# Attention phase's tail carried into the finishing phase: one shared block, reused on-chip memory, explicit waits for the hand-over

A Trainium2 kernel in raw Bass, reviewed for correctness before it was run.

## The reference

~~~python
import numpy as np
import jax
import jax.numpy as jnp
def _softmax(x, axis=-1):
    return jax.nn.softmax(x, axis=axis)
def _gelu(x):
    return jax.nn.gelu(x, approximate=True)
def _silu(x):
    return jax.nn.silu(x)
def _sigmoid(x):
    return jax.nn.sigmoid(x)
def _layernorm(x, axis=-1, eps=1e-05):
    m = jnp.mean(x, axis=axis, keepdims=True)
    v = jnp.var(x, axis=axis, keepdims=True)
    return (x - m) / jnp.sqrt(v + eps)
def _scatter_add(tgt, idx, src, axis=0):
    return tgt.at[idx].add(src)
def _segment_sum(src, seg, n):
    return jax.ops.segment_sum(src, seg, n)
kernel_name = 'mk_decoder_preln_d1_seqx_r2_e0172c'
def setup_inputs(seed: int=0):
    np.random.seed(seed)
    _w = jnp.asarray
    def _rec_inputs():
        import jax
        import jax.numpy as jnp
        _rk = jax.random.key(seed)
        x = 4.136e-05 + 0.9999 * jax.random.normal(jax.random.fold_in(_rk, 1), (2, 2048, 512), jnp.float32)
        _lenS = 2048 - jax.random.randint(jax.random.fold_in(_rk, 7), (2,), 0, max(1, 2048 // 4) + 1, jnp.int32)
        _lenS2 = 77 - jax.random.randint(jax.random.fold_in(_rk, 8), (2,), 0, max(1, 77 // 4) + 1, jnp.int32)
        _ctx_2048P = jax.random.normal(jax.random.fold_in(_rk, 11), (2, 16, 1024), jnp.float32)
        _ctx_2048c = jax.random.dirichlet(jax.random.fold_in(_rk, 511), 0.3 * jnp.ones((16,), jnp.float32), (2, 77))
        _ctx_2048t = jnp.einsum('bsk,bkd->bsd', _ctx_2048c, _ctx_2048P)
        _ctx_2048t = _ctx_2048t * jax.lax.rsqrt(jnp.mean(jnp.square(_ctx_2048t)) + 1e-12) * 0.953939
        ctx_2048 = -0.000392918 + 0.999932 * (_ctx_2048t + 0.3 * jax.random.normal(jax.random.fold_in(_rk, 611), (2, 77, 1024), jnp.float32))
        _validS = jnp.arange(2048)[None, :] < _lenS[:, None]
        _validS2 = jnp.arange(77)[None, :] < _lenS2[:, None]
        _causal = jnp.tril(jnp.ones((2048, 2048), dtype=bool))
        mask_BxS2_ik0 = jnp.where(jnp.broadcast_to(_validS2[:, :], (2, 77)), 0, 1).astype(jnp.int32)
        return (x, ctx_2048, mask_BxS2_ik0)
    x, ctx_2048, mask_BxS2_ik0 = _rec_inputs()
    def _L0_attn_setup():
        import jax, jax.numpy as jnp
        import numpy as np
        NUM_HEADS = 16
        def _heads(t, B, L, nh, hd):
            return t.reshape(B, L, nh, hd).transpose(0, 2, 1, 3)
        def _attention(q, k, v, bias):
            hd = q.shape[-1]
            scores = jnp.einsum('bhqd,bhkd->bhqk', q, k) / jnp.sqrt(jnp.float32(hd))
            if bias is not None:
                scores = scores + bias[None, None]
            attn = jax.nn.softmax(scores, axis=-1)
            return jnp.einsum('bhqk,bhkd->bhqd', attn, v)
        key = jax.random.key(seed)
        ks = jax.random.split(key, 5)
        B, L, H = (4, 512, 512)
        s = 0.02
        return {'x': jax.random.normal(ks[0], (B, L, H), jnp.float32), 'Wq': jax.random.normal(ks[1], (H, H), jnp.float32) * s, 'Wkv_short': jax.random.normal(ks[2], (H, 2 * H), jnp.float32) * s, 'Wkv_long': jax.random.normal(ks[3], (H, 2 * H), jnp.float32) * s, 'Wo': jax.random.normal(ks[4], (H, H), jnp.float32) * s, 'mix_weight': jnp.float32(0.5), 'decay_factor': jnp.float32(0.95)}
    _L0_attn_all = _L0_attn_setup()
    _L0_attn_in = {k: v for k, v in _L0_attn_all.items() if k in ('Wq', 'Wkv_short', 'Wkv_long', 'Wo', 'mix_weight', 'decay_factor')}
    del _L0_attn_all
    def _L0_xattn_setup():
        import jax, jax.numpy as jnp
        import numpy as np
        UNITS = 512
        NUM_HEADS = 8
        def _split_heads(x, n):
            B, S, D = x.shape
            return x.reshape(B, S, n, D // n).transpose(0, 2, 1, 3)
        key = jax.random.key(seed)
        k1, k2, k3 = jax.random.split(key, 3)
        B, S = (8, 512)
        memory = jax.random.normal(k1, (B, S, 2 * UNITS), dtype=jnp.float32)
        query = jax.random.normal(k2, (B, S, UNITS), dtype=jnp.float32)
        seq_mask = jax.random.randint(k3, (B, S), 0, 2, dtype=jnp.int32)
        b = jnp.zeros((1,), dtype=jnp.float32)
        return {'memory': memory, 'query': query, 'seq_mask': seq_mask, 'b': b}
    _L0_xattn_all = _L0_xattn_setup()
    _L0_xattn_in = {k: v for k, v in _L0_xattn_all.items() if k in ('b',)}
    del _L0_xattn_all
    def _L0_ffn_setup():
        import jax, jax.numpy as jnp
        import numpy as np
        BLOCK = 16
        _GRID = jnp.array([0.0, 0.5, 1.0, 1.5, 2.0, 3.0, 4.0, 6.0], dtype=jnp.float32)
        _MID = jnp.array([0.25, 0.75, 1.25, 1.75, 2.5, 3.5, 5.0], dtype=jnp.float32)
        def fp4_quant_dequant(x):
            shape = x.shape
            xb = x.reshape(shape[:-1] + (shape[-1] // BLOCK, BLOCK))
            scale = jnp.max(jnp.abs(xb), axis=-1, keepdims=True) / 6.0
            scale = jnp.maximum(scale, jnp.float32(1e-12))
            xn = xb / scale
            idx = jnp.searchsorted(_MID, jnp.abs(xn))
            q = _GRID[idx] * jnp.sign(xn) * scale
            return q.reshape(shape)
        def fp4_linear(x, w):
            xq = fp4_quant_dequant(x)
            wq = fp4_quant_dequant(w)
            return jnp.einsum('bsk,nk->bsn', xq, wq)
        key = jax.random.key(seed)
        k1, k2, k3, k4 = jax.random.split(key, 4)
        H, I = (512, 1408)
        x = jax.random.normal(k1, (4, 2048, H), dtype=jnp.float32)
        w_gate = jax.random.normal(k2, (I, H), dtype=jnp.float32) * 0.02
        w_up = jax.random.normal(k3, (I, H), dtype=jnp.float32) * 0.02
        w_down = jax.random.normal(k4, (H, I), dtype=jnp.float32) * 0.02
        return {'x': x, 'w_gate': w_gate, 'w_up': w_up, 'w_down': w_down}
    _L0_ffn_all = _L0_ffn_setup()
    _L0_ffn_in = {k: v for k, v in _L0_ffn_all.items() if k in ('w_gate', 'w_up', 'w_down')}
    del _L0_ffn_all
    return {'x': x, 'ctx_2048': ctx_2048, 'mask_BxS2_ik0': mask_BxS2_ik0, 'L0_attn_Wq': _L0_attn_in['Wq'], 'L0_attn_Wkv_short': _L0_attn_in['Wkv_short'], 'L0_attn_Wkv_long': _L0_attn_in['Wkv_long'], 'L0_attn_Wo': _L0_attn_in['Wo'], 'L0_attn_mix_weight': _L0_attn_in['mix_weight'], 'L0_attn_decay_factor': _L0_attn_in['decay_factor'], 'L0_xattn_b': _L0_xattn_in['b'], 'L0_ffn_w_gate': _L0_ffn_in['w_gate'], 'L0_ffn_w_up': _L0_ffn_in['w_up'], 'L0_ffn_w_down': _L0_ffn_in['w_down']}
def reference(x, ctx_2048, mask_BxS2_ik0, L0_attn_Wq, L0_attn_Wkv_short, L0_attn_Wkv_long, L0_attn_Wo, L0_attn_mix_weight, L0_attn_decay_factor, L0_xattn_b, L0_ffn_w_gate, L0_ffn_w_up, L0_ffn_w_down):
    import jax
    import jax.numpy as jnp
    def _L0_attn_ref(x, Wq, Wkv_short, Wkv_long, Wo, mix_weight, decay_factor):
        import jax, jax.numpy as jnp
        import numpy as np
        NUM_HEADS = 16
        def _heads(t, B, L, nh, hd):
            return t.reshape(B, L, nh, hd).transpose(0, 2, 1, 3)
        def _attention(q, k, v, bias):
            hd = q.shape[-1]
            scores = jnp.einsum('bhqd,bhkd->bhqk', q, k) / jnp.sqrt(jnp.float32(hd))
            if bias is not None:
                scores = scores + bias[None, None]
            attn = jax.nn.softmax(scores, axis=-1)
            return jnp.einsum('bhqk,bhkd->bhqd', attn, v)
        B, L, H = x.shape
        nh = NUM_HEADS
        hd = H // nh
        q = _heads(x @ Wq, B, L, nh, hd)
        kv_s = x @ Wkv_short
        k_s = _heads(kv_s[..., :H], B, L, nh, hd)
        v_s = _heads(kv_s[..., H:], B, L, nh, hd)
        pos = jnp.arange(L, dtype=jnp.float32)
        decay_bias = -jnp.abs(pos[None, :] - pos[:, None]) * (1.0 - decay_factor)
        out_short = _attention(q, k_s, v_s, decay_bias)
        kv_l = x @ Wkv_long
        k_l = _heads(kv_l[..., :H], B, L, nh, hd)
        v_l = _heads(kv_l[..., H:], B, L, nh, hd)
        out_long = _attention(q, k_l, v_l, None)
        alpha = jax.nn.sigmoid(mix_weight)
        out = alpha * out_short + (1.0 - alpha) * out_long
        out = out.transpose(0, 2, 1, 3).reshape(B, L, H)
        return out @ Wo
    def _L0_xattn_ref(memory, query, seq_mask, b):
        import jax, jax.numpy as jnp
        import numpy as np
        UNITS = 512
        NUM_HEADS = 8
        def _split_heads(x, n):
            B, S, D = x.shape
            return x.reshape(B, S, n, D // n).transpose(0, 2, 1, 3)
        H = NUM_HEADS
        depth = UNITS // H
        Q = _split_heads(query, H) * depth ** (-0.5)
        k_mem, v_mem = jnp.split(memory, 2, axis=2)
        K = _split_heads(k_mem, H)
        V = _split_heads(v_mem, H)
        logits = jnp.einsum('bhqd,bhkd->bhqk', Q, K) + b[0]
        mask = seq_mask.astype(jnp.float32)[:, None, None, :]
        logits = logits + -1e+30 * (1.0 - mask)
        weights = jax.nn.softmax(logits, axis=-1)
        out = jnp.einsum('bhqk,bhkd->bhqd', weights, V)
        B, _, S, _ = out.shape
        return out.transpose(0, 2, 1, 3).reshape(B, S, UNITS)
    def _L0_ffn_ref(x, w_gate, w_up, w_down):
        import jax, jax.numpy as jnp
        import numpy as np
        BLOCK = 16
        _GRID = jnp.array([0.0, 0.5, 1.0, 1.5, 2.0, 3.0, 4.0, 6.0], dtype=jnp.float32)
        _MID = jnp.array([0.25, 0.75, 1.25, 1.75, 2.5, 3.5, 5.0], dtype=jnp.float32)
        def fp4_quant_dequant(x):
            shape = x.shape
            xb = x.reshape(shape[:-1] + (shape[-1] // BLOCK, BLOCK))
            scale = jnp.max(jnp.abs(xb), axis=-1, keepdims=True) / 6.0
            scale = jnp.maximum(scale, jnp.float32(1e-12))
            xn = xb / scale
            idx = jnp.searchsorted(_MID, jnp.abs(xn))
            q = _GRID[idx] * jnp.sign(xn) * scale
            return q.reshape(shape)
        def fp4_linear(x, w):
            xq = fp4_quant_dequant(x)
            wq = fp4_quant_dequant(w)
            return jnp.einsum('bsk,nk->bsn', xq, wq)
        gate = fp4_linear(x, w_gate)
        y = fp4_linear(x, w_up)
        h = jax.nn.silu(gate) * y
        return fp4_linear(h, w_down)
    x = x + _L0_attn_ref(_layernorm(x, axis=-1), L0_attn_Wq, L0_attn_Wkv_short, L0_attn_Wkv_long, L0_attn_Wo, L0_attn_mix_weight, L0_attn_decay_factor)
    x = x + _L0_xattn_ref(ctx_2048, _layernorm(x, axis=-1), mask_BxS2_ik0, L0_xattn_b)
    x = x + _L0_ffn_ref(_layernorm(x, axis=-1), L0_ffn_w_gate, L0_ffn_w_up, L0_ffn_w_down)
    return x
_drawn_inputs = setup_inputs
def setup_inputs(seed=0):
    import zlib
    import numpy as np
    out = dict(_drawn_inputs(seed))
    spreads = {}
    factors = {'L0_attn_Wq': 8.0,
     'L0_attn_Wkv_short': 3.875,
     'L0_attn_Wkv_long': 8.0,
     'L0_attn_Wo': 3.903}
    for name, (base, spread) in spreads.items():
        noise = np.random.default_rng([zlib.crc32(name.encode()), seed]).standard_normal(out[name].shape)
        drawn = base * np.exp(spread * noise) if base else spread * noise
        out[name] = jnp.asarray(drawn.astype(out[name].dtype))
    for name, factor in factors.items():
        out[name] = (out[name] * factor).astype(out[name].dtype)
    return out
~~~

## The kernel before

This version passed the check below.

Parts that the change does not touch are left out, as marked.

~~~python
from contextlib import ExitStack
import concourse.bass as bass
from concourse import mybir
F32 = mybir.dt.float32
F16 = mybir.dt.float16
I32 = mybir.dt.int32
U32 = mybir.dt.uint32
ALU = mybir.AluOpType
ACT = mybir.ActivationFunctionType
AX = mybir.AxisListType
P = 128
B, L, H = 2, 2048, 512
NH, HD = 16, 32
KT = H // P
BANK = 512
EPS = 1e-5
class Rises:
    def __init__(self, sem, per_pass, step=1, credit=0):
        self.sem, self.per_pass, self.step, self.credit = sem, per_pass, step, credit
    def at(self, n, k):
        return n * (self.per_pass * self.step) + (self.credit * self.per_pass + k) * self.step
    def before(self, n, k):
        return self.at(n, k) - self.per_pass * self.step
def wait_apart(eng, rises, value, passed):
    eng.wait_ge(rises.sem, value)
    eng.sem_inc(passed, 1)
def give_credit(pool, counts):
    for s in counts:
        if s.credit:
            pool.sem_inc(s.sem, s.credit * s.per_pass * s.step)
FF = 1408
FT = FF // P
FP4 = 16
ROUNDER = 1.5 * 2.0 ** 22
EXPONENT = 0x7F800000
SHADE = 1.0 - 2.0 ** -24
# ... lines 37 to 66 left out
PENDING = {}
def prepare(nc, mix_weight, decay_factor, gates, kinkA, kinkB, pos_scr, first_loads):
    kept = ExitStack()
    pos16 = kept.enter_context(nc.sbuf_tensor("pos_parts", [P, 8, L // P], F16))
    PENDING["positions"] = kept, pos16, pos_scr
    with ExitStack() as ctx:
        sb = lambda name, shape, dt: ctx.enter_context(nc.sbuf_tensor(name, shape, dt))
        sem = lambda name: ctx.enter_context(nc.semaphore(name))
# ... lines 75 to 124 left out
GROUP = 512
NG = L // GROUP
TG = GROUP // P
QKT = 3 * H // P
VT = 2 * TG
JOBS = 3
EXTRA = FT - B * NG
DOWN_TILES = (6, FT - 6)
JOB_WIDE = max(H, max(DOWN_TILES) * P)
JOB_AT = ((0, 3, 6, 9, 12, 14), (0, 3, 7, 12, 14, 16), (0, 3, 7))
JOB_TURNED = ((4, 7, 10, 13, 16, 18), (5, 8, 11, 15, 17, 19), (5, 8, 11))
MEASURE, NORM = 5, 9
UPSCALE = 64.0
PRODUCTS = ((0, 0), (0, 1), (1, 0))
def group_of(x, n):
    return x[bass.ds(n, 1), :, :].rearrange("o (t p) d -> p (o t) d", p=P)
def project(nc, x, w, weights, xg, x_in, qk_scr, v_scr, w_gate, w_up, w_down, wgu, wd_scr):
    kept, pos16, pos_scr = PENDING["positions"]
    with kept, ExitStack() as ctx:
        sb = lambda name, shape, dt: ctx.enter_context(nc.sbuf_tensor(name, shape, dt))
        ps = lambda name, shape, dt: ctx.enter_context(nc.psum_tensor(name, shape, dt))
        sem = lambda name: ctx.enter_context(nc.semaphore(name))
# ... lines 147 to 185 left out
        v_stored = [Rises(nc.alloc_semaphore(f"p_v_stored{i}"), 1, 16, credit=1) for i in range(2)]
# ... lines 187 to 206 left out
        def turned_to(kind, row, width, part):
            if kind == 2:
                return down_T[:, part, 0:width // P, :]
            return f16_parts(wgu[:, :, :, :])[:, 0:KT, kind, part, bass.ds(row * P, P)]
        def over_groups(eng, group):
            with nc.Fori(0, B * NG // 2 - 1, engines=[eng.engine], hint_back_edge=True) as m:
                for u in range(2):
                    group(m * 2 + u, u, 2)
            for u in range(2):
                group(B * NG - 2 + u, u, 1 - u)
        def bank_free(eng, n, j):
            k = j - 4
            if k < 0:
                t, a = divmod(k + VT, 2)
                s = (vs_done, vl_done)[a]
                eng.wait_ge(s.sem, s.before(n, t + 1))
            elif k < QKT:
                eng.wait_ge(lo_done.sem, lo_done.at(n, k + 1))
            else:
                t, a = divmod(k - QKT, 2)
                s = (vs_done, vl_done)[a]
                eng.wait_ge(s.sem, s.at(n, t + 1))
        @block.sync
        def _(sp):
# ... lines 231 to 252 left out
            def group(n, u, left):
# ... lines 254 to 256 left out
                for m in range(QKT):
                    sp.wait_ge(lo_done.sem, lo_done.at(n, m + 1))
                    sp.dma_start(qk_scr[m // KT, bass.ds(n // NG, 1), (m % KT) * P:(m % KT + 1) * P, :,
                                        bass.ds(n % NG, 1), :].rearrange("o p two u n -> (o p) (two u) n"),
                                 parts[:, m % 4, :, :]).then_inc(stored[m % 4].sem, 16)
                    after_product(n, u, left, m)
                for m in range(QKT, QKT + VT):
# ... lines 264 to 271 left out
            for s in stored:
                sp.wait_ge(s.sem, s.at(B * NG - 1, s.per_pass))
            sp.wait_ge(down_stored.sem, down_stored.at(B * NG - 1, 2))
        @block.gpsimd
# ... lines 276 to 358 left out
        def _(act):
# ... lines 360 to 375 left out
            def group(n, u, left):
                for m in range(QKT):
# ... lines 378 to 380 left out
                    s = stored[m % 4]
                    act.wait_ge(s.sem, s.at(n, m // 4) if m >= 4 else s.before(n, s.per_pass))
                    nc.scalar.activation(parts[:, m % 4, 0, :], mm[:, m % 4, :], ACT.Copy,
                                         scale=(scale if m < KT else 1.0) / UPSCALE).then_inc(hi_done.sem, 1)
# ... lines 385 to 459 left out
KB = L // P
NQ = L // BANK
CHUNKS = KB * NQ
UNITS = 4
PASSES = B * NH // 2
PBUF = 8
TURN = 7
PARTS3 = 3 * HD
NPOS = 6
MROW = PARTS3 + NPOS
ASTEPS = 10
TURN_MAX = 10
INVERT = 5
WEIGH = 10
MIX = 11
BY_POOL = (0, 1, 3, 5, 7, 9, 11, 13, 14)
BY_DMA = ((2, 6, 10), (4, 8, 12, 15))
ADDS = len(BY_POOL) - 1
POURS = [len(blocks) for blocks in BY_DMA]
COUNT_POURED = (14, KB + 3)
COUNT_ADDED = KB + 1
TAKE_SUMS = 5
def adds_until(kb):
    return max(1, BY_POOL.index(kb))
def chunks_of(i):
    k = (i - ASTEPS) % KB * NQ
    return (1 if i < ASTEPS else 2), list(range(k, k + NQ))
EARLY = (KB - ASTEPS) * NQ
def attend(nc, qk_scr, v_scr, gates, kinkA, kinkB, pos_scr, attn_scr):
    with ExitStack() as ctx:
        sb = lambda name, shape, dt: ctx.enter_context(nc.sbuf_tensor(name, shape, dt))
        ps = lambda name, shape, dt: ctx.enter_context(nc.psum_tensor(name, shape, dt))
        sem = lambda name: ctx.enter_context(nc.semaphore(name))
        q_op = [sb(f"q_operand{w}", [P, L], F16) for w in range(UNITS)]
        q_up = [sb(f"q_operand_above{w}", [P, L], F16) if w % 2 == 0 else None for w in range(UNITS)]
        k_op = [sb(f"k_operand{w}", [P, L], F16) for w in range(UNITS)]
        v_op = sb("v_operand", [P, UNITS, KB, HD], F32)
        ones = sb("ones", [P, HD], F32)
        probs = sb("probs_T", [P, PBUF, L], F32)
        added_sum = sb("probs_added", [P, 2, L], F32)
        poured_sum = [sb(f"probs_poured{i}", [P, L], F32) for i in range(2)]
        rowmax = sb("rowmax_parts", [P, 2, KB, NQ], F32)
        negmax = sb("negmax", [P, 2, KB], F32)
        maxT = sb("negmax_T", [KB, 2, P], F16)
# ... lines 504 to 526 left out
        roundm = Rises(sem("a_max_rounded"), UNITS)
        scoredB = Rises(sem("a_scored_kq"), UNITS * CHUNKS)
        expd = Rises(sem("a_exp"), UNITS * CHUNKS, credit=1)
        summed = Rises(sem("a_pv"), UNITS * KB, credit=1)
        added = Rises(sem("a_added"), UNITS * ADDS, credit=1)
        poured = [Rises(sem(f"a_poured{i}"), UNITS * POURS[i], 16) for i in range(2)]
        counted = Rises(sem("a_counted"), UNITS, credit=1)
        counted_poured = [Rises(sem(f"a_counted_poured{i}"), UNITS, credit=1) for i in range(2)]
        taken = Rises(sem("a_o_taken"), UNITS, credit=1)
        sums_out = Rises(sem("a_sums_out"), UNITS, credit=1)
        inverted = Rises(sem("a_inverted"), UNITS * NQ)
        weighed = Rises(sem("a_weighed"), UNITS, credit=1)
        mixed = Rises(sem("a_mixed"), 2)
        stored = [Rises(sem(f"a_stored{p}"), NQ, 16, credit=1) for p in range(2)]
        block = ctx.enter_context(nc.Block())
        def after(w, n, last, steps=1):
            return (w + steps, n) if w + steps < UNITS else None if last else (w + steps - UNITS, n + 1)
        def unit_before(w, n, first):
            return (w - 1, n) if w > 0 else None if first else (UNITS - 1, n - 1)
        def load_positions(eng, w):
            one, minus_one = (pos_scr[r:r + 1, :].to_broadcast([3, L]) for r in (6, 7))
            for dst, src in ((k_op[w], (one, pos_scr[0:3, :], pos_scr[6:7, :])), (q_op[w], (pos_scr[3:6, :], one)),
                             (q_up[w], (pos_scr[0:3, :], minus_one))):
                for third, part in enumerate(src):
                    row = PARTS3 + 3 * third
                    eng.dma_start(dst[row:min(row + 3, MROW + third // 2), :], part).then_inc(rows[w // 2], 16)
        def v_was_written(eng):
            for s in v_written:
                eng.wait_ge(s.sem, s.at(B * NG - 1, 1))
        @block.sync
        def _(sp):
            def load(w, n):
# ... lines 559 to 569 left out
                if not isinstance(n, int) or n > 0:
                    sp.wait_ge(summed.sem, summed.before(n, (w + 1) * KB))
                if w == 0 and isinstance(n, int) and n == 0:
                    v_was_written(sp)
                sp.dma_start(v_op[:, w, :, :], v_scr[a, bass.ds(head, 1), :, :, :].rearrange("o p k d -> p (o k) d"))\
                    .then_inc(s, 16)
            def place_max(w, n):
                sp.wait_ge(roundm.sem, roundm.at(n, w + 1))
                for dst in (q_op[w], q_up[w]) if w % 2 == 0 else (q_op[w],):
                    sp.dma_start(dst[MROW:MROW + 1, :], maxT[:, w % 2, :]).then_inc(maxrow[w].sem, 16)
            def store(p, n):
                sp.wait_ge(mixed.sem, mixed.at(n, p + 1))
                for qt in range(NQ):
                    dst = attn_scr[bass.ds(n * 2 + p, 1), :, qt * BANK:(qt + 1) * BANK]
                    sp.dma_start(dst.rearrange("o d q -> (o d) q"), o_mix[qt * HD:(qt + 1) * HD, p, :])\
                        .then_inc(stored[p].sem, 16)
            load(0, 0)
            load_positions(sp, 2)
# ... lines 588 to 594 left out
            def one_pass(n, first, last):
                for w in range(UNITS):
                    if after(w, n, last):
                        place_max(*after(w, n, last))
                    if w == 0 and not first:
                        store(1, n - 1)
                    if w == 2:
                        store(0, n)
                    if not last:
                        sp.wait_ge(scoredB.sem, scoredB.at(n, (w + 1) * CHUNKS))
                        load(w, n + 1)
            one_pass(0, True, False)
            with nc.Fori(0, (PASSES - 2) // TURN, engines=[sp.engine], hint_back_edge=True) as m:
                for i in range(TURN):
                    one_pass(m * TURN + (i + 1), False, False)
            one_pass(PASSES - 1, False, True)
            store(1, PASSES - 1)
            for s in stored:
                sp.wait_ge(s.sem, s.at(PASSES - 1, s.per_pass))
        @block.gpsimd
        def _(pool):
            give_credit(pool, [maxed, expd, summed, added, counted, taken, sums_out, weighed] + counted_poured + stored)
            nc.gpsimd.memset(ones[:, :], 1.0).then_inc(consts, 1)
            nc.gpsimd.memset(ident[:, :], 0.0).then_inc(chain, 1)
            pool.wait_ge(chain, 1)
            nc.gpsimd.affine_select(out=ident[:, :], in_=ident[:, :], compare_op=ALU.not_equal, fill=1.0, base=0,
                                    pattern=[[-1, P]], channel_multiplier=1).then_inc(chain, 1)
            pool.wait_ge(chain, 2)
# ... lines 623 to 628 left out
            def add(w, n, b):
                total = added_sum[:, w % 2, :]
                wait_apart(pool, expd, expd.at(n, (w * KB + b + 1) * NQ), passed)
                if b == 1:
                    first = probs[:, 0, :]
                    wait_apart(pool, counted, counted.at(n, w - 1), passed)
                else:
                    first = total
                    wait_apart(pool, added, added.at(n, w * ADDS + adds_until(b) - 1), passed)
                nc.gpsimd.tensor_tensor(total, first, probs[:, b % PBUF, :], ALU.add).then_inc(added.sem, 1)
            def pour(w, n, b, c):
                i = BY_DMA[c].index(b)
                wait_apart(pool, expd, expd.at(n, (w * KB + b + 1) * NQ), passed)
                if i == 0:
                    wait_apart(pool, counted_poured[c], counted_poured[c].at(n, w), passed)
                    nc.gpsimd.dma_start(poured_sum[c][:, :], probs[:, b % PBUF, :]).then_inc(poured[c].sem, 16)
                else:
                    wait_apart(pool, poured[c], poured[c].at(n, w * POURS[c] + i), passed)
                    nc.gpsimd.dma_start(poured_sum[c][:, :], probs[:, b % PBUF, :], accum_op=ALU.add)\
                        .then_inc(poured[c].sem, 16)
            def one_pass(n):
                for w in range(UNITS):
# ... lines 651 to 659 left out
        def _(act):
            def round_max(w, n):
                act.wait_ge(turned.sem, turned.at(n, w + 1))
                if w >= 2:
                    act.wait_ge(maxrow[w - 2].sem, maxrow[w - 2].at(n, maxrow[w - 2].per_pass))
                elif not isinstance(n, int) or n > 0:
                    s = maxrow[w + 2]
                    act.wait_ge(s.sem, s.before(n, s.per_pass))
                nc.scalar.copy(maxT[:, w % 2, :], pt[0:KB, 0:P]).then_inc(roundm.sem, 1)
            def take_sums(w, n):
                act.wait_ge(counted_poured[1].sem, counted_poured[1].at(n, w + 1))
                act.wait_ge(weighed.sem, weighed.at(n, w))
# ... lines 672 to 674 left out
            def one_pass(n, first, last):
                for w in range(UNITS):
                    back = unit_before(w, n, first)
                    for kb in range(KB):
# ... lines 679 to 682 left out
                        u, b = divmod(w * KB + kb - PBUF, KB)
                        act.wait_ge(summed.sem, summed.at(n, u * KB + b + 1))
                        if b in BY_POOL:
                            act.wait_ge(added.sem, added.at(n, u * ADDS + adds_until(b)))
                        elif u >= 0 or not first:
                            c = int(b in BY_DMA[1])
                            act.wait_ge(poured[c].sem, poured[c].at(n, u * POURS[c] + BY_DMA[c].index(b) + 1))
                        for qt in range(NQ):
                            k = (w * KB + kb) * NQ + qt
                            act.wait_ge(scoredB.sem, scoredB.at(n, k + 1))
                            nc.scalar.activation(probs[:, kb % PBUF, qt * BANK:(qt + 1) * BANK], pb[:, k % 2, :], ACT.Exp)\
                                .then_inc(expd.sem, 1)
            one_pass(0, True, False)
            with nc.Fori(0, (PASSES - 2) // TURN, engines=[act.engine], hint_back_edge=True) as m:
                for i in range(TURN):
                    one_pass(m * TURN + (i + 1), False, False)
            one_pass(PASSES - 1, False, True)
            take_sums(UNITS - 1, PASSES - 1)
        @block.vector
        def _(dve):
            def max_chunk(w, n, c):
                k = w * CHUNKS + c
                dve.wait_ge(scoredA.sem, scoredA.at(n, k + 1))
                nc.vector.reduce_max(rowmax[:, w % 2, c // NQ, c % NQ:c % NQ + 1], pa[:, k % 3, :], AX.X)\
                    .then_inc(maxed.sem, 1)
            def negate(w, n):
                dve.wait_ge(maxed.sem, maxed.at(n, (w + 1) * (CHUNKS + 1) - 1))
# ... lines 710 to 716 left out
            def take(w, n):
                dve.wait_ge(summed.sem, summed.at(n, (w + 1) * KB))
                nc.vector.tensor_copy(oT[:, w % 2, :], po[:, :]).then_inc(taken.sem, 1)
            def invert(w, n, r):
                dve.wait_ge(sums_out.sem, sums_out.at(n, w + 1))
                nc.vector.reciprocal(inv[:, r * P:(r + 1) * P], sums[:, r * P:(r + 1) * P]).then_inc(inverted.sem, 1)
            def weigh(w, n):
                dve.wait_ge(taken.sem, taken.at(n, w + 1))
                dve.wait_ge(inverted.sem, inverted.at(n, (w + 1) * NQ))
                nc.vector.scalar_tensor_tensor(o_w[:, w % 2, :], oT[:, w % 2, :], gates[:, 3 + w % 2:4 + w % 2], inv[:, :],
                                               ALU.mult, ALU.mult).then_inc(weighed.sem, 1)
            def mix(p, n):
                dve.wait_ge(weighed.sem, weighed.at(n, 2 * p + 2))
                dve.wait_ge(stored[p].sem, stored[p].before(n, NQ))
                nc.vector.tensor_tensor(o_mix[:, p, :], o_w[:, 0, :], o_w[:, 1, :], ALU.add).then_inc(mixed.sem, 1)
            def one_pass(n, first, last):
                for w in range(UNITS):
                    ahead, back = after(w, n, last), unit_before(w, n, first)
                    for i in range(KB):
                        if i == KB - 1:
                            take(w, n)
                        if back and INVERT <= i < INVERT + NQ:
                            invert(*back, i - INVERT)
                        if back and i == WEIGH:
                            weigh(*back)
                        distance, chunks = chunks_of(i)
                        unit = after(w, n, last, distance)
                        for c in chunks if unit else ():
                            max_chunk(*unit, c)
                            if c == CHUNKS - 1:
                                negate(*unit)
                        if back and i == MIX and back[0] % 2:
                            mix(back[0] // 2, back[1])
            one_pass(0, True, False)
            with nc.Fori(0, (PASSES - 2) // TURN, engines=[dve.engine], hint_back_edge=True) as m:
                for i in range(TURN):
                    one_pass(m * TURN + (i + 1), False, False)
            one_pass(PASSES - 1, False, True)
            end = (UNITS - 1, PASSES - 1)
            for r in range(NQ):
                invert(*end, r)
            weigh(*end)
            mix(1, PASSES - 1)
        @block.tensor
        def _(pe):
            pe.wait_ge(consts, 2)
            pe.wait_ge(rows[0], 16 * 7)
            def score(out, lhsT, rhs, start, stop):
                return nc.tensor.matmul(out, lhsT, rhs, start=start, stop=stop, skip_group_check=True)
            def runs(tile, chunk):
                r = tile - chunk * NQ
                if r < 0:
                    return [(0, NQ, 1)]
                if r >= NQ:
                    return [(0, NQ, -1)]
                return [x for x in ((0, r, -1), (r, 1, 0), (r + 1, NQ - 1 - r, 1)) if x[1]]
            def scores_for_max(w, n, c):
                t, kc = divmod(c, NQ)
                k = w * CHUNKS + c
                if c == 0:
                    pe.wait_ge(opened[w].sem, opened[w].at(n, opened[w].per_pass))
                if k >= 3:
                    pe.wait_ge(maxed.sem, maxed.at(n, k - 2 + (k - 3) // CHUNKS))
# ... lines 780 to 800 left out
            def scores_for_exp(w, n, kb, qt):
                if kb == 0 and qt == 0:
                    pe.wait_ge(maxrow[w].sem, maxrow[w].at(n, maxrow[w].per_pass))
                number = (w * KB + kb) * NQ + qt
                pe.wait_ge(expd.sem, expd.at(n, number - 1))
# ... lines 806 to 809 left out
                else:
                    for j, (r, m, side) in enumerate(runs(kb, qt)):
# ... lines 812 to 814 left out
                        if side == 0:
                            for part in range(2):
                                last = score(out, ident16[:, :], kinkB[:, part, :], False, part == 1)
                last.then_inc(scoredB.sem, 1)
            def times_v(w, n, kb):
                if kb == 0:
                    pe.wait_ge(taken.sem, taken.at(n, w))
                pe.wait_ge(expd.sem, expd.at(n, (w * KB + kb + 1) * NQ))
                for qt in range(NQ):
                    last = nc.tensor.matmul(po[qt * HD:(qt + 1) * HD, :], v_op[:, w, kb, :],
                                            probs[:, kb % PBUF, qt * BANK:(qt + 1) * BANK], start=kb == 0, stop=kb == KB - 1)
                last.then_inc(summed.sem, 1)
            def count(src, done, first, last):
                for qt in range(NQ):
                    mm = nc.tensor.matmul(pc[qt * HD:(qt + 1) * HD, :], ones[:, :], src[:, qt * BANK:(qt + 1) * BANK],
                                          start=first, stop=last)
                mm.then_inc(done.sem, 1)
            def count_poured(w, n, c):
                if c == 0:
                    pe.wait_ge(sums_out.sem, sums_out.at(n, w))
                pe.wait_ge(poured[c].sem, poured[c].at(n, (w + 1) * POURS[c]))
                count(poured_sum[c], counted_poured[c], c == 0, c == 1)
            def count_added(w, n):
                pe.wait_ge(added.sem, added.at(n, (w + 1) * ADDS))
                count(added_sum[:, w % 2, :], counted, False, False)
            def counts(w, n, i):
                for c in range(2):
                    if i == COUNT_POURED[c]:
# ... lines 843 to 853 left out
            def one_pass(n, first, last):
                for w in range(UNITS):
# ... lines 856 to 861 left out
                    for i in range(KB):
# ... lines 863 to 869 left out
                        if back:
                            counts(*back, KB + i)
                        scores(i + 1, 2)
                        maxima(0)
# ... lines 874 to 877 left out
                        maxima(2)
                        scores(i + 2, 0)
                        maxima(3)
                        scores(i + 2, 1)
            one_pass(0, True, False)
            with nc.Fori(0, (PASSES - 2) // TURN, engines=[pe.engine], hint_back_edge=True) as m:
                for i in range(TURN):
                    one_pass(m * TURN + (i + 1), False, False)
            one_pass(PASSES - 1, False, True)
            end = (UNITS - 1, PASSES - 1)
            for i in range(KB):
                counts(*end, KB + i)
CTX, CD = 77, 1024
XH, XD = 8, 64
PAIR = 2 * CTX
FW = 2 * P
PIECES = [(k * FW, min(FW, FF - k * FW)) for k in range(-(-FF // FW))]
HALVES = ((0, 3 * FW), (3 * FW, FF - 3 * FW))
HB = ((0, 4), (4, 4), (8, 3))
NT = B * L // P
MASKED = -1e30
ORDER_PE = (
# ... lines 900 to 903 left out
ORDER_DVE = (
# ... lines 905 to 908 left out
ORDER_ACT = (
# ... lines 910 to 914 left out
ORDER_POOL = (
    ("add cross", 0), ("low h1", -2), ("divide x", 0), ("round x", 0), ("low x", 0), ("low h0", -1),
)
DOWN_ORDER = [int(kind[-1]) for kind, _ in ORDER_PE if kind[:4] == "down"]
class Turns:
    def __init__(self, sem, order, kind):
        self.sem, self.values = sem, {}
        for i in range(-3, NT + 3):
            for name, ahead in order:
                if name.startswith(kind) and 0 <= i + ahead < NT:
                    self.values[int(name[-1]), i + ahead] = len(self.values) + 1
    def passed(self, eng, k, n):
        if n >= 0:
            eng.wait_ge(self.sem, self.values[k, n])
class Mark:
    def __init__(self, sem, per_tile=1, step=1):
        self.sem, self.per_tile, self.step = sem, per_tile, step
    def passed(self, eng, n, k=None):
        if n >= 0:
            eng.wait_ge(self.sem, (n * self.per_tile + (self.per_tile if k is None else k)) * self.step)
def over_tiles(order, slot):
    for i in range(-3, NT + 3):
        for kind, ahead in order:
            if 0 <= i + ahead < NT:
                slot(kind, i + ahead)
def finish(nc, x, attn_scr, wo, ctx_in, mask, bias, wgu, wd_scr, out):
    with ExitStack() as ctx:
        sb = lambda name, shape, dt: ctx.enter_context(nc.sbuf_tensor(name, shape, dt))
        ps = lambda name, shape, dt: ctx.enter_context(nc.psum_tensor(name, shape, dt))
        sem = lambda name: ctx.enter_context(nc.semaphore(name))
        wo_sb = sb("wo_sb", [P, KT, H], F32)
        wd = sb("w_down", [P, FT, 2, H], F16)
        ident = sb("identity", [P, P], F32)
        ident16 = sb("identity_f16", [P, P], F16)
        ctx_sb = sb("ctx_sb", [CTX, B, CD], F32)
        kx = sb("kx", [P, B, XH // 2, PAIR], F32)
# ... lines 951 to 996 left out
        M = lambda name, per=1, step=1: Mark(sem("f_" + name), per, step)
# ... lines 998 to 1011 left out
            ("x_divided", "x_masked", "x_rounder", "x_added", "x_rounded"))
        x_quant, x_hi, x_lo, xq_turned, xq_copied = (M(k) for k in ("x_quant", "x_hi", "x_lo", "xq_turned", "xq_copied"))
        T = lambda name, order, kind: Turns(sem("f_" + name), order, kind)
        gated, silued, hidden = T("gated", ORDER_PE, "ff"), T("silued", ORDER_ACT, "silu"), T("hidden", ORDER_DVE, "gate")
        links = [Rises(sem(f"f_link_h{i}"), Quantiser.steps - 1) for i in range(2)]
        h_quant, h_hi, h_lo = ([M(f"{k}{i}") for i in range(2)] for k in ("h_quant", "h_hi", "h_lo"))
        h_turned, downed = T("h_turned", ORDER_PE, "turn h"), T("down", ORDER_PE, "down")
        h_copied = T("h_copied", ORDER_ACT, "copy hT")
        summed3 = M("y")
        block = ctx.enter_context(nc.Block())
        @block.sync
        def _(sp):
            sp.dma_start(wo_sb[:, :, :], wo.rearrange("(c p) n -> p c n", p=P)).then_inc(weights, 16)
            sp.dma_start(ctx_sb[:, :, :], ctx_in.rearrange("b s d -> s b d")).then_inc(weights, 16)
            sp.dma_start(mask_i[:, :, :].rearrange("p b s -> p (b s)"),
                         mask.rearrange("(o b) s -> o (b s)", o=1).to_broadcast([P, B * CTX])).then_inc(weights, 16)
            sp.dma_start(bias_f[:, :], bias.rearrange("(o b) -> o b", o=1).to_broadcast([P, 1])).then_inc(weights, 16)
            def load(n):
                t = n % 2
                summed1.passed(sp, n - 2)
                sp.dma_start(aT[:, t, :, :], attn_scr[n // KB, :, n % KB * P:(n % KB + 1) * P]
                             .rearrange("(c p) q -> p c q", p=P)).then_inc(got[t].sem, 16)
                sp.dma_start(xt[:, t, :], x[n, :, :]).then_inc(got[t].sem, 16)
            def send(n):
                summed3.passed(sp, n)
                sp.dma_start(out[n, :, :], yo[:, n % 2, :]).then_inc(sent[n % 2].sem, 16)
            load(0)
            load(1)
            sp.dma_start(wd[:, :, :, :], f16_parts(wd_scr)).then_inc(wd_in, 16)
            for i in range(-2, NT + 2):
                if 2 <= i + 4 < NT:
                    load(i + 4)
                if 0 <= i - 2 < NT:
                    send(i - 2)
            for i in range(2):
                sent[i].passed(sp, NT // 2 - 1)
        @block.gpsimd
        def _(pool):
            nc.gpsimd.memset(ident[:, :], 0.0).then_inc(ident0, 1)
            pool.wait_ge(ident0, 1)
            nc.gpsimd.affine_select(out=ident[:, :], in_=ident[:, :], compare_op=ALU.not_equal, fill=1.0, base=0,
                                    pattern=[[-1, P]], channel_multiplier=1).then_inc(ident0, 1)
            pool.wait_ge(ident0, 2)
            nc.gpsimd.tensor_copy(ident16[:, :], ident[:, :]).then_inc(ready, 1)
            nc.gpsimd.memset(kx[:, :, :, :], 0.0).then_inc(ready, 1)
            nc.gpsimd.memset(eps[:, :], EPS).then_inc(ready, 1)
            by16 = lambda ap: ap.rearrange("p (b e) -> p b e", e=FP4)
            wide = lambda ap: ap.unsqueeze(2).to_broadcast([P, H // FP4, FP4])
            def slot(kind, n):
                if kind == "add cross":
# ... lines 1062 to 1089 left out
            over_tiles(ORDER_POOL, slot)
        @block.scalar
        def _(act):
            act.wait_ge(ready, 3)
            for b in range(B):
                act.wait_ge(k_turned, b + 1)
                kp = pl[:, b, 0:KT * CTX].rearrange("p (c s) -> p c s", s=CTX)
                for half in range(2):
                    nc.scalar.copy(kx[half * XD:(half + 1) * XD, b, :, half * CTX:(half + 1) * CTX],
                                   kp[half * XD:(half + 1) * XD, :, :]).then_inc(k_copied, 1)
            def warm(place, function):
                nc.scalar.activation(warmed[:, place:place + 1], eps[:, 0:1], function)
            def root(n, i):
                aggr[i].passed(act, n)
                nc.scalar.activation(std[i][:, :], mv[i][:, 1:2], ACT.Sqrt, bias=eps[:, 0:1]).then_inc(rooted[i].sem, 1)
            def normalise(n, i, src):
                shifted[i].passed(act, n)
                nc.scalar.activation(ln[i][:, :], src, ACT.Identity, bias=shift[i][:, 0:1], scale=rstd[i][:, 0:1])\
                    .then_inc(normed[i].sem, 1)
            def slot(kind, n):
# ... lines 1110 to 1166 left out
            over_tiles(ORDER_ACT, slot)
        @block.vector
        def _(dve):
            def link(ins, k):
                ins.then_inc(mask_link, 1)
                dve.wait_ge(mask_link, k)
            dve.wait_ge(weights, 64)
            link(nc.vector.tensor_copy(mask_f[:, :, :], mask_i[:, :, :]), 1)
            link(nc.vector.tensor_scalar(mask_f[:, :, :], mask_f[:, :, :], -1.0, 1.0, ALU.mult, ALU.add), 2)
            link(nc.vector.tensor_scalar(mask_f[:, :, :], mask_f[:, :, :], MASKED, bias_f[:, 0:1], ALU.mult, ALU.add), 3)
            for b in range(B):
                link(nc.vector.tensor_copy(mask_x[:, b, :, :], mask_f[:, b, :].unsqueeze(1).to_broadcast([P, XH, CTX])), 4 + b)
            quant_h = [Quantiser(nc, dve, links[i], scratch) for i in range(2)]
            def measure(n, i, src):
                nc.vector.bn_stats(stats[i][:, :], src).then_inc(stat[i].sem, 1)
                stat[i].passed(dve, n)
                nc.vector.bn_aggr(mv[i][:, :], stats[i][:, :]).then_inc(aggr[i].sem, 1)
            def scale_and_shift(n, i):
                rooted[i].passed(dve, n)
                normed[i].passed(dve, n - 1)
                nc.vector.reciprocal(rstd[i][:, :], std[i][:, :]).then_inc(inverted[i].sem, 1)
                inverted[i].passed(dve, n)
# ... lines 1189 to 1261 left out
                    quant_h[i](n, hid[:, a:a + w], hq[:, a:a + w], w, done=h_quant[i])
                elif kind == "add down":
                    downed.passed(dve, DOWN_ORDER[-1], n)
                    sent[n % 2].passed(dve, n // 2 - 1)
                    nc.vector.scalar_tensor_tensor(yo[:, n % 2, :], pd[:, :], 1.0 / UPSCALE, x2[:, n % 3, :], ALU.mult, ALU.add)\
                        .then_inc(summed3.sem, 1)
            over_tiles(ORDER_DVE, slot)
        @block.tensor
        def _(pe):
            pe.wait_ge(weights, 64)
            pe.wait_ge(ready, 3)
            for b in range(B):
                for c in range(KT):
                    last = nc.tensor.transpose(pl[:, b, c * CTX:(c + 1) * CTX], ctx_sb[:, b, c * P:(c + 1) * P],
                                               ident[0:CTX, 0:CTX])
                last.then_inc(k_turned, 1)
            pe.wait_ge(k_copied, 4)
            def slot(kind, n):
                if kind == "project":
                    got[n % 2].passed(pe, n // 2)
                    x_scaled.passed(pe, n - 1)
                    for c in range(KT):
                        last = nc.tensor.matmul(pl[:, 0, :], aT[:, n % 2, c, :], wo_sb[:, c, :], start=c == 0, stop=c == KT - 1)
                    last.then_inc(o_product.sem, 1)
                elif kind == "turn q":
                    normed[0].passed(pe, n)
# ... lines 1288 to 1362 left out
def kernel(**inputs):
# ... lines 1364 to 1368 left out
    for name, a in inputs.items():
# ... lines 1370 to 1373 left out
        aps[name] = nc.dram_tensor(name, a.shape, mybir.dt.from_np(a.dtype), kind="ExternalInput").ap()
    out = nc.dram_tensor("out", (B * L // P, P, H), F32, kind="ExternalOutput").ap()
    qk_scr = nc.dram_tensor("qk_parts_dram", (3, B, H, 2, NG, GROUP), F16, kind="Internal").ap()
    pos_scr = nc.dram_tensor("positions_dram", (8, L), F16, kind="Internal").ap()
    attn_scr = nc.dram_tensor("attention_dram", (B, H, L), F32, kind="Internal").ap()
    x = aps["x"]
    v_scr = nc.dram_tensor("v_dram", (2, B * NH, P, KB, HD), F32, kind="Internal").ap()
    x_groups = x.rearrange("b (g t) d -> (b g) t d", t=GROUP)
    wkv_s, wkv_l = aps["L0_attn_Wkv_short"], aps["L0_attn_Wkv_long"]
    wd_scr = nc.dram_tensor("w_down_dram", (P, FT, H), F32, kind="Internal").ap()
    with (nc.sbuf_tensor("w_gate_up", [P, KT, 2, FF], F32) as wgu, nc.sbuf_tensor("gates", [P, 8], F32) as gates,
          nc.sbuf_tensor("kink_qk", [P, P], F16) as kinkA, nc.sbuf_tensor("kink_kq", [P, 2, P], F16) as kinkB):
        with ExitStack() as ctx:
            w = ctx.enter_context(nc.sbuf_tensor("w_qkv", [P, KT, 5 * H], F32))
            xg = ctx.enter_context(nc.sbuf_tensor("x_groups", [P, 2, TG, H], F32))
            weights = [ctx.enter_context(nc.semaphore(f"p_weights{i}")) for i in range(5)]
            x_in = [ctx.enter_context(nc.semaphore(f"p_loaded{u}")) for u in range(2)]
# ... lines 1391 to 1404 left out
~~~

## The change

The change removes the block boundary between `attend` and `finish`, so that the weight loads, mask preparation and context transposes of the last phase run while the last attention unit is still being summed, normalised and stored. The attention semaphores and the block stay open in `held`. The attention tensors are released, so `finish` allocates over them. `operands_free`, `rest_free` and `first_batch_stored` hold back the first writes and loads, and the last unit's counts, sums, weighting and store are replayed from `tail` inside the engine programs of `finish`.

~~~diff
--- before.py
+++ after.py
@@ -478,19 +478,24 @@
 POURS = [len(blocks) for blocks in BY_DMA]
 COUNT_POURED = (14, KB + 3)
 COUNT_ADDED = KB + 1
 TAKE_SUMS = 5
+LATE_POURS = 2
+LATE_ADDS = 0
+class Tail:
+    pass
 def adds_until(kb):
     return max(1, BY_POOL.index(kb))
 def chunks_of(i):
     k = (i - ASTEPS) % KB * NQ
     return (1 if i < ASTEPS else 2), list(range(k, k + NQ))
 EARLY = (KB - ASTEPS) * NQ
 def attend(nc, qk_scr, v_scr, gates, kinkA, kinkB, pos_scr, attn_scr):
+    held = ExitStack()
     with ExitStack() as ctx:
         sb = lambda name, shape, dt: ctx.enter_context(nc.sbuf_tensor(name, shape, dt))
         ps = lambda name, shape, dt: ctx.enter_context(nc.psum_tensor(name, shape, dt))
-        sem = lambda name: ctx.enter_context(nc.semaphore(name))
+        sem = lambda name: held.enter_context(nc.semaphore(name))
         q_op = [sb(f"q_operand{w}", [P, L], F16) for w in range(UNITS)]
         q_up = [sb(f"q_operand_above{w}", [P, L], F16) if w % 2 == 0 else None for w in range(UNITS)]
         k_op = [sb(f"k_operand{w}", [P, L], F16) for w in range(UNITS)]
         v_op = sb("v_operand", [P, UNITS, KB, HD], F32)
@@ -537,13 +542,27 @@
         inverted = Rises(sem("a_inverted"), UNITS * NQ)
         weighed = Rises(sem("a_weighed"), UNITS, credit=1)
         mixed = Rises(sem("a_mixed"), 2)
         stored = [Rises(sem(f"a_stored{p}"), NQ, 16, credit=1) for p in range(2)]
-        block = ctx.enter_context(nc.Block())
+        block = held.enter_context(nc.Block())
         def after(w, n, last, steps=1):
             return (w + steps, n) if w + steps < UNITS else None if last else (w + steps - UNITS, n + 1)
         def unit_before(w, n, first):
             return (w - 1, n) if w > 0 else None if first else (UNITS - 1, n - 1)
+        tail = Tail()
+        PENDING["tail"] = tail
+        def operands_free(eng):
+            eng.wait_ge(scoredB.sem, scoredB.at(PASSES - 1, scoredB.per_pass))
+        def rest_free(eng):
+            for s in (summed, added):
+                eng.wait_ge(s.sem, s.at(PASSES - 1, s.per_pass) - LATE_ADDS * (s is added))
+            for s in poured:
+                eng.wait_ge(s.sem, s.at(PASSES - 1, s.per_pass) - 16 * LATE_POURS * (s is poured[1]))
+        def first_batch_stored(eng):
+            for s in stored:
+                eng.wait_ge(s.sem, s.at(PASSES - 2, s.per_pass))
+        tail.held, tail.block = held, block
+        tail.operands_free, tail.rest_free, tail.first_batch_stored = operands_free, rest_free, first_batch_stored
         def load_positions(eng, w):
             one, minus_one = (pos_scr[r:r + 1, :].to_broadcast([3, L]) for r in (6, 7))
             for dst, src in ((k_op[w], (one, pos_scr[0:3, :], pos_scr[6:7, :])), (q_op[w], (pos_scr[3:6, :], one)),
                              (q_up[w], (pos_scr[0:3, :], minus_one))):
@@ -607,11 +626,13 @@
             with nc.Fori(0, (PASSES - 2) // TURN, engines=[sp.engine], hint_back_edge=True) as m:
                 for i in range(TURN):
                     one_pass(m * TURN + (i + 1), False, False)
             one_pass(PASSES - 1, False, True)
-            store(1, PASSES - 1)
-            for s in stored:
-                sp.wait_ge(s.sem, s.at(PASSES - 1, s.per_pass))
+            def store_last():
+                store(1, PASSES - 1)
+                for s in stored:
+                    sp.wait_ge(s.sem, s.at(PASSES - 1, s.per_pass))
+            tail.store = store_last
         @block.gpsimd
         def _(pool):
             give_credit(pool, [maxed, expd, summed, added, counted, taken, sums_out, weighed] + counted_poured + stored)
             nc.gpsimd.memset(ones[:, :], 1.0).then_inc(consts, 1)
@@ -696,9 +717,9 @@
             with nc.Fori(0, (PASSES - 2) // TURN, engines=[act.engine], hint_back_edge=True) as m:
                 for i in range(TURN):
                     one_pass(m * TURN + (i + 1), False, False)
             one_pass(PASSES - 1, False, True)
-            take_sums(UNITS - 1, PASSES - 1)
+            tail.take_sums = lambda: take_sums(UNITS - 1, PASSES - 1)
         @block.vector
         def _(dve):
             def max_chunk(w, n, c):
                 k = w * CHUNKS + c
@@ -751,13 +772,14 @@
             with nc.Fori(0, (PASSES - 2) // TURN, engines=[dve.engine], hint_back_edge=True) as m:
                 for i in range(TURN):
                     one_pass(m * TURN + (i + 1), False, False)
             one_pass(PASSES - 1, False, True)
-            end = (UNITS - 1, PASSES - 1)
-            for r in range(NQ):
-                invert(*end, r)
-            weigh(*end)
-            mix(1, PASSES - 1)
+            def finish_heads():
+                for r in range(NQ):
+                    invert(UNITS - 1, PASSES - 1, r)
+                weigh(UNITS - 1, PASSES - 1)
+                mix(1, PASSES - 1)
+            tail.finish_heads = finish_heads
         @block.tensor
         def _(pe):
             pe.wait_ge(consts, 2)
             pe.wait_ge(rows[0], 16 * 7)
@@ -883,11 +905,10 @@
             with nc.Fori(0, (PASSES - 2) // TURN, engines=[pe.engine], hint_back_edge=True) as m:
                 for i in range(TURN):
                     one_pass(m * TURN + (i + 1), False, False)
             one_pass(PASSES - 1, False, True)
-            end = (UNITS - 1, PASSES - 1)
-            for i in range(KB):
-                counts(*end, KB + i)
+            tail.count_added = lambda: count_added(UNITS - 1, PASSES - 1)
+            tail.count_poured = lambda: count_poured(UNITS - 1, PASSES - 1, 1)
 CTX, CD = 77, 1024
 XH, XD = 8, 64
 PAIR = 2 * CTX
 FW = 2 * P
@@ -937,9 +958,10 @@
         for kind, ahead in order:
             if 0 <= i + ahead < NT:
                 slot(kind, i + ahead)
 def finish(nc, x, attn_scr, wo, ctx_in, mask, bias, wgu, wd_scr, out):
-    with ExitStack() as ctx:
+    tail = PENDING["tail"]
+    with tail.held, ExitStack() as ctx:
         sb = lambda name, shape, dt: ctx.enter_context(nc.sbuf_tensor(name, shape, dt))
         ps = lambda name, shape, dt: ctx.enter_context(nc.psum_tensor(name, shape, dt))
         sem = lambda name: ctx.enter_context(nc.semaphore(name))
         wo_sb = sb("wo_sb", [P, KT, H], F32)
@@ -1017,13 +1039,15 @@
         h_quant, h_hi, h_lo = ([M(f"{k}{i}") for i in range(2)] for k in ("h_quant", "h_hi", "h_lo"))
         h_turned, downed = T("h_turned", ORDER_PE, "turn h"), T("down", ORDER_PE, "down")
         h_copied = T("h_copied", ORDER_ACT, "copy hT")
         summed3 = M("y")
-        block = ctx.enter_context(nc.Block())
+        block = tail.block
         @block.sync
         def _(sp):
+            tail.operands_free(sp)
             sp.dma_start(wo_sb[:, :, :], wo.rearrange("(c p) n -> p c n", p=P)).then_inc(weights, 16)
             sp.dma_start(ctx_sb[:, :, :], ctx_in.rearrange("b s d -> s b d")).then_inc(weights, 16)
+            tail.rest_free(sp)
             sp.dma_start(mask_i[:, :, :].rearrange("p b s -> p (b s)"),
                          mask.rearrange("(o b) s -> o (b s)", o=1).to_broadcast([P, B * CTX])).then_inc(weights, 16)
             sp.dma_start(bias_f[:, :], bias.rearrange("(o b) -> o b", o=1).to_broadcast([P, 1])).then_inc(weights, 16)
             def load(n):
@@ -1034,10 +1058,12 @@
                 sp.dma_start(xt[:, t, :], x[n, :, :]).then_inc(got[t].sem, 16)
             def send(n):
                 summed3.passed(sp, n)
                 sp.dma_start(out[n, :, :], yo[:, n % 2, :]).then_inc(sent[n % 2].sem, 16)
+            tail.first_batch_stored(sp)
             load(0)
             load(1)
+            tail.store()
             sp.dma_start(wd[:, :, :, :], f16_parts(wd_scr)).then_inc(wd_in, 16)
             for i in range(-2, NT + 2):
                 if 2 <= i + 4 < NT:
                     load(i + 4)
@@ -1046,8 +1072,10 @@
             for i in range(2):
                 sent[i].passed(sp, NT // 2 - 1)
         @block.gpsimd
         def _(pool):
+            tail.operands_free(pool)
+            tail.rest_free(pool)
             nc.gpsimd.memset(ident[:, :], 0.0).then_inc(ident0, 1)
             pool.wait_ge(ident0, 1)
             nc.gpsimd.affine_select(out=ident[:, :], in_=ident[:, :], compare_op=ALU.not_equal, fill=1.0, base=0,
                                     pattern=[[-1, P]], channel_multiplier=1).then_inc(ident0, 1)
@@ -1096,8 +1124,9 @@
                 kp = pl[:, b, 0:KT * CTX].rearrange("p (c s) -> p c s", s=CTX)
                 for half in range(2):
                     nc.scalar.copy(kx[half * XD:(half + 1) * XD, b, :, half * CTX:(half + 1) * CTX],
                                    kp[half * XD:(half + 1) * XD, :, :]).then_inc(k_copied, 1)
+            tail.take_sums()
             def warm(place, function):
                 nc.scalar.activation(warmed[:, place:place + 1], eps[:, 0:1], function)
             def root(n, i):
                 aggr[i].passed(act, n)
@@ -1175,8 +1204,9 @@
             link(nc.vector.tensor_scalar(mask_f[:, :, :], mask_f[:, :, :], -1.0, 1.0, ALU.mult, ALU.add), 2)
             link(nc.vector.tensor_scalar(mask_f[:, :, :], mask_f[:, :, :], MASKED, bias_f[:, 0:1], ALU.mult, ALU.add), 3)
             for b in range(B):
                 link(nc.vector.tensor_copy(mask_x[:, b, :, :], mask_f[:, b, :].unsqueeze(1).to_broadcast([P, XH, CTX])), 4 + b)
+            tail.finish_heads()
             quant_h = [Quantiser(nc, dve, links[i], scratch) for i in range(2)]
             def measure(n, i, src):
                 nc.vector.bn_stats(stats[i][:, :], src).then_inc(stat[i].sem, 1)
                 stat[i].passed(dve, n)
@@ -1267,15 +1297,17 @@
                         .then_inc(summed3.sem, 1)
             over_tiles(ORDER_DVE, slot)
         @block.tensor
         def _(pe):
+            tail.count_added()
             pe.wait_ge(weights, 64)
             pe.wait_ge(ready, 3)
             for b in range(B):
                 for c in range(KT):
                     last = nc.tensor.transpose(pl[:, b, c * CTX:(c + 1) * CTX], ctx_sb[:, b, c * P:(c + 1) * P],
                                                ident[0:CTX, 0:CTX])
                 last.then_inc(k_turned, 1)
+            tail.count_poured()
             pe.wait_ge(k_copied, 4)
             def slot(kind, n):
                 if kind == "project":
                     got[n % 2].passed(pe, n // 2)
~~~

## The check

The check is the build for the chip, then a run in the instruction-level simulator with its race detector on. The run must end, and the outputs must be finite and agree with the reference within bounds. The ways it can end:

A. it passes
B. a data race: two accesses to the same memory (SBUF, PSUM or DRAM) that nothing orders, a PSUM bank conflict among them
C. a semaphore race: a wait that different increments can meet, or an increment or clear that is not ordered with a wait and can change what the wait sees
D. deadlock or hang: instructions wait on each other for ever, whether the build finds the cycle, the simulator stops, or the run times out
E. NaN or inf turns up in an output or on the way
F. wrong values: finite, but they differ from the reference by more than the check allows
G. a read of memory that was never written or still holds another tile's data, or an access out of bounds
H. the build refuses the kernel: no space, an operand or instruction that the hardware rules do not allow, or a check of the builder such as low-precision accumulation
I. the chip stops the program with an error

## The review, before the run

**Memory reuse carries the most risk.** `ctx` closes at the end of `attend`, yet `count_added`, `count_poured`, `take_sums`, `finish_heads` and `store_last` still use its tensors. Both phases allocate above `w_gate_up`, `gates` and the kinks. The offsets below assume in-order stack allocation from that common base.

- Attention: `q_op` 0–16384, `q_up` to 24576, `k_op` to 40960, `v_op` to 49152, `ones` 49152–49280, `probs` to 114816, `added_sum` to 131200, `poured_sum` to 147584. The small buffers follow.
- Finish: `wo_sb` 0–8192, `wd` to 30720, `ident` to 31232, `ident16` to 31488, `ctx_sb` to 39680, `kx` to 44608. The rest is not shown.

**Overlays that hold.**
- `wo_sb` and `ctx_sb` lie wholly over q/k operands. `operands_free` waits for the final `scoredB` (16 × 256 = 4096), after every score matmul in PE order.
- `kx` reaches into `v_op`. Pool clears it after `rest_free` (all of `summed`), and ACT writes it only after `ready`.
- `LATE_POURS = 2` leaves blocks 12 and 15 pending, which are `probs` slots 4 (from 82048) and 7 (from 106624). Early finish buffers probably end well below them. Pours of one chain are serialised by `wait_apart`, so total − 32 names one state.
- `wd` is loaded after `tail.store()`, over operands already free.

**Overlay that does not hold.** Both late counts use `ones[:, :]` as the stationary operand: `nc.tensor.matmul(pc[...], ones[:, :], src[...])`. `ones` sits 4544 bytes past the end of `kx`.
- If the masks follow `kx`, `mask_i` (616), `mask_f` (616) and `mask_x` (4928) cover 44608 to about 50768. In any order one of them lands on `ones`.
- If `aT` and `xt` (probably 4096 each) come first, the second lands on it.
- All of these are written early. DVE writes `mask_f` and `mask_x` after `dve.wait_ge(weights, 64)`, and SP loads `aT`/`xt` after `rest_free` and `first_batch_stored`.
- None of those waits covers `counted` or `counted_poured[1]`. `rest_free` waits only for `summed`, `added` and `poured`.
- PE runs `tail.count_poured()` after `weights`, `ready`, the transposes and the last pour, so nothing orders its read of `ones` against that write. The value would also be bad: a mask entry of 0 or about −1e30 in place of 1.0.

The late buffers `sums`, `inv`, `oT`, `o_w` and `o_mix` start above 147584. They are safe if finish ends below that, which is likely but not visible.

**PSUM.** PE writes `pl` while `pc` is still accumulating and `po` may still be read by `take`. This is safe if `pl` lies over `pa`, as the usual declaration order suggests. The order `c == 0`, added, `c == 1` keeps one start and one stop.

**Deadlock.** SP issues all four `weights` DMAs and loads 0 and 1 before `tail.store()`. Pool gives `ready`, PE transposes, ACT copies, PE counts, ACT gives `sums_out`, DVE mixes, SP stores. There is no cycle. `k_copied` is awaited after `count_poured`, and ACT copies before `take_sums`.

**DRAM.** `load(0)` and `load(1)` read batch 0. `first_batch_stored` covers passes up to 14, and batch 0 ends with pass 7. Batch 1 tiles load after the full `stored` wait. `mix` waits for the previous store, so the shared DMA semaphore is unambiguous.

**Builder.** `with tail.held, ExitStack() as ctx` releases finish's semaphores before the block ends, and each engine enters the same block twice. Both depend on library behaviour that is not shown. The semaphore count looks under the 256 on the core, of which some are reserved.

**Numerics.** The arithmetic is unchanged.

The least trusted place is `ones` under the early finish buffers, because `rest_free` omits the counts.

A 0.36, B 0.46, C 0.04, D 0.03, E 0.02, F 0.03, G 0.02, H 0.04, I 0.00

Forecast: B

## The result

The version failed with a data race.

~~~text
RaceCondition: Single-core race (core 0)
WRITE(mask_x) without proper synchronization with prior op READ(ones) which is PE instruction #18377, but this WRITE is only synchronized with PE instructions through #18364.
Prior Instruction I-55125 :  PE Matmult wait:S[a_poured1]>=4096 out=[dt.float32@sums_set:[[512, 32], [1, 512]]] in=[dt.float32@probs_poured1_set:[[2048, 128], [1, 512]], dt.float32@ones_set:[[32, 128], [1, 32]]] start_tensor_calc=False stop_tensor_calc=True tile_size=(128, 32) tile_position=(0, 0) 
Current Instruction I-51681 : DVE TensorCopy wait:S[f_mask_link]>=4 out=[dt.float32@mask_x_set+616:[[1232, 128], [1, 616]]] in=[dt.float32@mask_f_set+77:[[154, 128], [0, 8], [1, 77]]]  update:S[f_mask_link]++1
~~~

## The repair

A later version passed the same check. Against the failing version:

~~~diff
--- before.py
+++ after.py
@@ -1197,21 +1197,21 @@
         @block.vector
         def _(dve):
             def link(ins, k):
                 ins.then_inc(mask_link, 1)
                 dve.wait_ge(mask_link, k)
             dve.wait_ge(weights, 64)
             link(nc.vector.tensor_copy(mask_f[:, :, :], mask_i[:, :, :]), 1)
             link(nc.vector.tensor_scalar(mask_f[:, :, :], mask_f[:, :, :], -1.0, 1.0, ALU.mult, ALU.add), 2)
             link(nc.vector.tensor_scalar(mask_f[:, :, :], mask_f[:, :, :], MASKED, bias_f[:, 0:1], ALU.mult, ALU.add), 3)
+            tail.finish_heads()
             for b in range(B):
                 link(nc.vector.tensor_copy(mask_x[:, b, :, :], mask_f[:, b, :].unsqueeze(1).to_broadcast([P, XH, CTX])), 4 + b)
-            tail.finish_heads()
             quant_h = [Quantiser(nc, dve, links[i], scratch) for i in range(2)]
             def measure(n, i, src):
                 nc.vector.bn_stats(stats[i][:, :], src).then_inc(stat[i].sem, 1)
                 stat[i].passed(dve, n)
                 nc.vector.bn_aggr(mv[i][:, :], stats[i][:, :]).then_inc(aggr[i].sem, 1)
             def scale_and_shift(n, i):
                 rooted[i].passed(dve, n)
                 normed[i].passed(dve, n - 1)
                 nc.vector.reciprocal(rstd[i][:, :], std[i][:, :]).then_inc(inverted[i].sem, 1)
~~~

## Why

The fault is a write-after-read race on the SBUF bytes that hold `ones`. `attend` allocates `ones` in `ctx`, which closes when `attend` returns, so `finish` allocates its own tensors over those bytes. The last unit's counts now run inside `finish`, and both `tail.count_added()` and `tail.count_poured()` still read `ones[:, :]` as the stationary operand.

The tool names the two accesses. The read waits on `S[a_poured1]>=4096`. `count_poured` waits for `poured[c].at(n, (w + 1) * POURS[c])` with n = 15, w = 3 and 4 pours per unit: 15·16·16 + 16·16 = 4096. With `stop_tensor_calc=True` and `tile_position=(0, 0)` this is the first of the four matmuls of the last unit's `count_poured`, c = 1.

The write goes to `mask_x_set+616` from `mask_f_set+77`. Since 616 = 8·77, it is the `b == 1` trip of the `mask_x` loop. Its wait, `f_mask_link >= 4`, is the one left by the `b == 0` trip.

What lets DVE reach that write is `dve.wait_ge(weights, 64)`, its own `mask_link` chain and its earlier program. Behind `weights` stand `operands_free` and `rest_free` on SP. These wait for `scoredB`, `summed`, `added` and `poured` (less 32 for `poured[1]`). None waits for `counted` or `counted_poured[1]`, the semaphores raised by the replayed matmuls that read `ones`.

The numbers agree. The write is ordered with PE only through #18364, and the read is #18377. Four `count_added` matmuls, eight transposes and the first `count_poured` matmul make 13. This holds if stand-alone waits are not numbered, and #18364 is then the last instruction before the replayed tail. On that count the reads in `count_added` are unordered too.

The layout fits as well. With 4-byte elements and `mask_i`, `mask_f`, `mask_x` in that order directly after `kx` at 44608, `mask_x` runs from about 45840 to about 50768. Its second half starts at about 48304 and covers `ones` at 49152. The `finish` allocations between `kx` and `mask_x` are not printed, so these offsets are inferred. The message itself proves the overlap.

The repair moves one line: `tail.finish_heads()` now stands before the `mask_x` loop.
- `invert` first waits for `sums_out` of the last unit.
- `take_sums` on ACT gives that only after `act.wait_ge(counted_poured[1].sem, ...)`. The increment line itself is among those left out.
- `counted_poured[1]` rises with the last matmul of `count_poured`. TensorE completes matmuls in program order, so `count_added` has finished too.

Both `mask_x` copies are thus behind every read of `ones`. This is a real order and not a silenced check. It adds no cycle, because counts, context transposes, `k_copied` and `take_sums` need nothing from `mask_x`. The diff has no other lines.

The three `mask_f` steps stay early, and the repaired version passed. So they, and the early DMAs into other `finish` buffers, conflict with nothing that the checker saw. Moving only the `b == 1` copy might suffice, since the report names that trip; not run.

The evidence does not show whether the output would have been wrong. The run stopped at the race, with the read recorded as the prior access.

## On a chip

It can do harm on a chip: the engines run independently, and the Trainium skill page "Trainium Architecture — The Big Picture" calls unsynchronised access to the same memory a real hazard. If DVE wrote `mask_x` before PE finished `count_added` or `count_poured`, the last unit's softmax sums could be built with mask values of about −1e30 or 0 (plus the bias) in place of 1.0. How often that order would occur was not run.

## The review in hindsight

The review was right on the letter and on the bytes. The deciding step was to lay out both phases from their common base and then ask which late readers `rest_free` leaves out: "None of those waits covers `counted` or `counted_poured[1]`." It also named `mask_x` as a candidate writer and gave the range 44608 to about 50768, which fits the reported write.

It could not choose between the masks and `aT`/`xt` as the overlapping buffer, because the allocations after `kx` are left out; the run settled that.

One small flaw: the size "`mask_x` (4928)" assumes four-byte elements without saying so. No line printed before the run gives the dtype; the message does, with `dt.float32` and a row of 1232 elements, which is 4928 bytes.

## What to carry to other kernels

When a phase's last work is moved past the point where its tensors are released, list every operand that work still reads or writes, constants such as a tile of ones included. For each one, find which new tensor lies on its bytes and which wait holds that tensor's first write. A wait on the producers of the late work does not cover its reads: the new writer must be ordered after the last reader, as here by a wait for a semaphore raised by that reader, or for something downstream of it. Here, moving the overlapping write behind an existing wait on that chain passed the check.
